# A change to a kernel

A Trainium2 kernel in Tile. Each change is traced through the code before it is run; then its result is given, and at the end why.

## The inputs

From the reference program:

~~~python
kernel_name = 'mk_conv_preact_d2_conv_nhwc64_970ad4'
~~~

The reference program's inputs, by name, type and shape:

~~~text
x: float32 [1, 512, 512, 64]
L0_conv_src_mask: int32 [1, 512]
L0_conv_norm_scale: float32 [64]
L0_conv_norm_bias: float32 [64]
L0_conv_Wl: float32 [64, 128]
L0_conv_bl: float32 [128]
L0_conv_Wr: float32 [64, 128]
L0_conv_br: float32 [128]
L0_conv_Wlg: float32 [64, 128]
L0_conv_blg: float32 [128]
L0_conv_Wrg: float32 [64, 128]
L0_conv_brg: float32 [128]
L0_conv_Wog: float32 [64, 128]
L0_conv_bog: float32 [128]
L0_conv_out_norm_scale: float32 [128]
L0_conv_out_norm_bias: float32 [128]
L0_conv_Wo: float32 [128, 64]
L0_conv_bo: float32 [64]
L1_conv_src_mask: int32 [1, 512]
L1_conv_norm_scale: float32 [64]
L1_conv_norm_bias: float32 [64]
L1_conv_Wl: float32 [64, 128]
L1_conv_bl: float32 [128]
L1_conv_Wr: float32 [64, 128]
L1_conv_br: float32 [128]
L1_conv_Wlg: float32 [64, 128]
L1_conv_blg: float32 [128]
L1_conv_Wrg: float32 [64, 128]
L1_conv_brg: float32 [128]
L1_conv_Wog: float32 [64, 128]
L1_conv_bog: float32 [128]
L1_conv_out_norm_scale: float32 [128]
L1_conv_out_norm_bias: float32 [128]
L1_conv_Wo: float32 [128, 64]
L1_conv_bo: float32 [64]
~~~

## The kernel

This version passes the check below.

~~~python
from contextlib import ExitStack
import concourse.bass as bass
import concourse.tile as tile
from concourse import mybir
from concourse._compat import with_exitstack
from concourse.masks import make_identity
F32 = mybir.dt.float32
I32 = mybir.dt.int32
AF = mybir.ActivationFunctionType
ALU = mybir.AluOpType
AX = mybir.AxisListType
PSUM = bass.MemoryType.PSUM
DRAM = bass.MemoryType.DRAM
P = 128
WIN = 4
NEAR = 2 * WIN + 1
S = 64
JC = 128
JW = 16
JU = 8
JQ = 4
NU = JC // JU
HB = 8
HA = 16
NA = 3
NB = 32
GN_EPS = 1e-5
LN_EPS = 1e-6
_NAMES = [
    "src_mask", "norm_scale", "norm_bias", "Wl", "bl", "Wr", "br", "Wlg", "blg", "Wrg", "brg",
    "Wog", "bog", "out_norm_scale", "out_norm_bias", "Wo", "bo",
]
def col(v: bass.AP) -> bass.AP:
    return v.rearrange("(p o) -> p o", o=1)
def row(v: bass.AP) -> bass.AP:
    return v.rearrange("(o n) -> o n", o=1)
def mid(v: bass.AP, n: int) -> bass.AP:
    p, c = v.shape
    return v.unsqueeze(1).broadcast_to([p, n, c])
def last(v: bass.AP, n: int) -> bass.AP:
    p, c = v.shape
    return v.unsqueeze(2).broadcast_to([p, c, n])
class Block:
    def __init__(self, s: int, lo: int, hi: int):
        self.s, self.lo, self.hi, self.m = s, lo, hi, hi - lo
def row_blocks(n: int) -> list:
    step = S - 2 * WIN
    starts = list(range(0, n - S, step)) + [n - S]
    blocks, done = [], 0
    for s in starts:
        hi = S if s + S == n else S - WIN
        blocks.append(Block(s, done - s, hi))
        done = s + hi
    return sorted(blocks, key=lambda b: b.m)
@with_exitstack
def tile_two_banded_layers(
    ctx: ExitStack,
    tc: tile.TileContext,
    x: bass.AP,
    layers: list,
    out: bass.AP,
):
    nc = tc.nc
    _, L, _, D = x.shape
    H = layers[0]["Wl"].shape[1]
    x, out = x[0], out[0]
    G = D // 2
    blocks = row_blocks(L)
    LH = L // 2
    const = ctx.enter_context(tc.tile_pool(name="const", bufs=1))
    sm = ctx.enter_context(tc.tile_pool(name="sm", bufs=2))
    dram = ctx.enter_context(tc.tile_pool(name="dram", bufs=1, space=DRAM))
    ps2 = ctx.enter_context(tc.tile_pool(name="ps2", bufs=2, space=PSUM))
    first = ctx.enter_context(ExitStack())
    ps = first.enter_context(tc.tile_pool(name="ps", bufs=3, space=PSUM))
    psa = first.enter_context(tc.tile_pool(name="psa", bufs=1, space=PSUM))
    mid_x = dram.tile([L, L, D], F32, name="mid_x")
    slab = S * (S + 2 * WIN) * HA
    size = H // HA * slab
    left_of = dram.tile([len(blocks), size], F32, name="left_of")
    ident = const.tile([P, P], F32, name="ident")
    make_identity(nc, ident)
    all_ones = const.tile([P, P], F32, name="all_ones")
    nc.vector.memset(all_ones, 1.0)
    ones_row = const.tile([1, P], F32, name="ones_row")
    nc.vector.memset(ones_row, 1.0)
    same = const.tile([P, D], F32, name="same")
    nc.vector.tensor_tensor(same, ident[:, :D], ident[:, D:], ALU.add)
    pair = const.tile([P, G], F32, name="pair")
    nc.vector.tensor_reduce(pair, same.rearrange("p (g t) -> p g t", t=2), AX.X, ALU.add)
    nc.vector.tensor_scalar(
        same.rearrange("p (g t) -> p g t", t=2), last(pair, 2), 1.0 / (2.0 * L * L), None, ALU.mult
    )
    def one_bank():
        return ps.tile([P, 512], F32, tag="ps", name="bank")
    def two_banks():
        return ps2.tile([P, 1024], F32, tag="ps2", name="banks")
    def rsqrt(o: bass.AP, v: bass.AP, vec=nc.vector, e=nc.vector):
        p, n = v.shape
        t, u = (
            sm.tile([P, 3 * NB], F32, tag=f"rsqrt{i}", name="rsqrt", bufs=1)[:p, :n]
            for i in range(2)
        )
        vec.tensor_scalar(
            o.bitcast(I32), v.bitcast(I32), -0.5, float(0x5F3759DF), ALU.mult, ALU.add
        )
        e.tensor_tensor(t, o, o, ALU.mult)
        e.tensor_tensor(t, t, v, ALU.mult)
        e.tensor_scalar(u, t, -10.0 / 3.0, None, ALU.add)
        e.tensor_tensor(t, t, u, ALU.mult)
        e.tensor_scalar(t, t, 5.0, None, ALU.add)
        e.tensor_tensor(o, o, t, ALU.mult)
        e.tensor_tensor(t, o, o, ALU.mult)
        e.tensor_tensor(t, t, v, ALU.mult)
        e.tensor_scalar(t, t, -27.0 / 1024.0, 0.5625, ALU.mult, ALU.add)
        e.tensor_tensor(o, o, t, ALU.mult)
    PARTS = (
        ("right", 2 * H), ("left", 2 * H), ("gate", H), ("Wo", D), ("ob", 1), ("add", 2 * D),
        ("m", LH), ("m2", LH), ("near", NEAR * JQ),
    )
    n_pack = sum(n for _, n in PARTS)
    def views(pack: bass.AP) -> dict:
        r, at = {}, 0
        for nm, n in PARTS:
            r[nm] = pack[:, at : at + n]
            at += n
        return r
    def runs(n0: int, n1: int):
        n = n0
        while n < n1:
            r, k = divmod(n, NEAR)
            m = min(NEAR - k, n1 - n)
            yield n - n0, r, k, m
            n += m
    def strided(v: bass.AP, at: int, *dims) -> bass.AP:
        return bass.AP(tensor=v.tensor, offset=v.offset + at, ap=[list(d) for d in dims])
    def fetch_layer(i: int, w: dict, tmp) -> dict:
        def new(nm: str, shape: list, dt=F32):
            f[nm] = tmp.tile(shape, dt, name=f"{nm}_{i}")
            return f[nm]
        f = {}
        load = nc.scalar.dma_start
        new("raw", [P, 5 * H])
        new("ns", [P, 1])
        new("nb", [P, 1])
        for e in range(2):
            part = slice(e * D, (e + 1) * D)
            for n, nm in enumerate(("r", "rg", "l", "lg", "og")):
                load(f["raw"][part, n * H : (n + 1) * H], w[f"W{nm}"])
            load(f["ns"][part], col(w["norm_scale"]))
            load(f["nb"][part], col(w["norm_bias"]))
        new("brow", [1, 5 * H])
        for n, nm in enumerate(("r", "rg", "l", "lg", "og")):
            load(f["brow"][:, n * H : (n + 1) * H], row(w[f"b{nm}"]))
        load(new("osc", [H, 1]), col(w["out_norm_scale"]))
        load(new("obr", [H, 1]), col(w["out_norm_bias"]))
        load(new("wo", [H, D]), w["Wo"])
        load(new("bo", [1, D]), row(w["bo"]))
        load(new("mi", [1, L], I32), w["src_mask"])
        load(new("mq", [P, JQ], I32), w["src_mask"][0].rearrange("(q r) -> q r", r=JQ))
        nc.gpsimd.memset(new("ci", [P, JQ, NEAR], I32), 0)
        load(f["ci"][1 : P - 1], strided(w["src_mask"], JQ - WIN, (JQ, P - 2), (1, JQ), (1, NEAR)))
        m = w["src_mask"]
        for r in range(JQ):
            load(f["ci"][:1, r, WIN - r :], m[:, : NEAR - WIN + r])
            load(f["ci"][P - 1 :, r, : NEAR - 1 - r], m[:, L - NEAR + 1 + r :])
        return f
    def solve_layer(i: int, f: dict, r: dict, tmp, half: bass.AP):
        raw, brow = f["raw"], f["brow"]
        nc.vector.tensor_scalar(brow, brow, 1.0 / D, None, ALU.mult)
        hb = tmp.tile([P, P], F32, tag="hb", name=f"hb{i}")
        nc.vector.tensor_scalar(hb, half, f["nb"], None, ALU.mult)
        aug = tmp.tile([P, 5 * H], F32, tag="aug", name=f"aug{i}")
        nc.vector.tensor_scalar(aug, raw, f["ns"], None, ALU.mult)
        for nm, lo, hi in (("right", 0, 2), ("left", 2, 4), ("gate", 4, 5)):
            lo, hi = lo * H, hi * H
            pm = one_bank()[:, : hi - lo]
            nc.tensor.matmul(pm, lhsT=half, rhs=aug[:, lo:hi], start=True, stop=True)
            pb = one_bank()[:, : hi - lo]
            nc.tensor.matmul(pb, lhsT=hb, rhs=raw[:, lo:hi], start=True, stop=False)
            nc.tensor.matmul(pb, lhsT=ones_row, rhs=brow[:, lo:hi], start=False, stop=True)
            nc.vector.tensor_tensor(r[nm], aug[:, lo:hi], pm, ALU.subtract)
            nc.vector.tensor_tensor(r[nm], r[nm], pb, ALU.add)
        osc = f["osc"]
        tiny = tmp.tile([H, 1], F32, tag="tiny", name=f"tiny{i}")
        nc.vector.tensor_tensor(tiny, osc, osc, ALU.mult)
        nc.vector.tensor_scalar(tiny, tiny, 1e-37, None, ALU.is_lt)
        keep_os = tmp.tile([H, 1], F32, tag="keep_os", name=f"keep_os{i}")
        nc.vector.tensor_scalar(keep_os, tiny, -1.0, 1.0, ALU.mult, ALU.add)
        nc.vector.tensor_tensor(osc, osc, keep_os, ALU.mult)
        nc.vector.tensor_scalar(tiny, tiny, 1e-18, None, ALU.mult)
        nc.vector.tensor_tensor(osc, osc, tiny, ALU.add)
        inv = tmp.tile([H, 1], F32, tag="inv", name=f"inv{i}")
        nc.vector.reciprocal(inv, osc)
        nc.vector.tensor_tensor(r["ob"], f["obr"], inv, ALU.mult)
        nc.vector.tensor_scalar(r["Wo"], f["wo"], osc, None, ALU.mult)
        pb = one_bank()
        nc.tensor.matmul(pb[:, :D], lhsT=ones_row, rhs=f["bo"], start=True, stop=True)
        add = r["add"].rearrange("p (t c) -> p t c", c=D)
        nc.vector.tensor_copy(add[:, 0, :], pb[:, :D])
        mf = tmp.tile([1, L], F32, tag="mf", name=f"mf{i}")
        nc.vector.tensor_copy(mf, f["mi"])
        pm = one_bank()
        nc.tensor.matmul(pm[:, :L], lhsT=ones_row, rhs=mf, start=True, stop=True)
        for e in range(2):
            part = slice(e * S, (e + 1) * S)
            for o in range(2):
                to = r["m"][part].rearrange("p (c n o k) -> p o c n k", n=JC // 4, o=2, k=2)[:, o]
                of = pm[part, e * LH : (e + 1) * LH].rearrange(
                    "p (c n k o) -> p o c n k", n=JC // 4, o=2, k=2
                )[:, o]
                q = JW // 4
                nc.vector.tensor_copy(to[:, :, :q], of[:, :, JC // 4 - q :])
                nc.vector.tensor_copy(to[:, :, q:], of[:, :, : JC // 4 - q])
        nc.vector.tensor_tensor(r["m2"], r["m"], r["m"], ALU.mult)
        nc.vector.tensor_copy(r["near"].rearrange("p (r k) -> p r k", k=NEAR), f["ci"])
        mq = tmp.tile([P, JQ], F32, tag="mqf", name=f"mqf{i}")
        nc.vector.tensor_copy(mq, f["mq"])
        nc.vector.tensor_tensor(mq, mq, mq, ALU.mult)
        near = r["near"].rearrange("p (r k) -> p r k", k=NEAR)
        nc.vector.tensor_tensor(near, near, last(mq, NEAR), ALU.mult)
    def shifted(i: int, r: dict, tmp):
        add = r["add"].rearrange("p (t c) -> p t c", c=D)
        if i == 0:
            bias = tmp.tile([P, G], F32, name="bias")
            nc.vector.tensor_reduce(
                bias, add[:, 0, :].rearrange("p (g t) -> p g t", t=2), AX.X, ALU.add
            )
            nc.vector.scalar_tensor_tensor(bias, bias, 0.5, total, ALU.mult, ALU.add)
            spread(shift, bias)
        op = ALU.add if i else ALU.subtract
        nc.vector.tensor_tensor(add[:, 0, :], add[:, 0, :], shift, op)
        nc.vector.tensor_copy(add[:, 1, :], add[:, 0, :])
    def spread(o: bass.AP, v: bass.AP):
        nc.vector.tensor_copy(o.rearrange("p (g t) -> p g t", t=2), last(v, 2))
    ga = const.tile([P, D], F32, name="ga")
    gb = const.tile([P, D], F32, name="gb")
    shift = const.tile([P, D], F32, name="shift")
    total = const.tile([P, G], F32, name="total")
    fewer = const.tile([P, 2 * D], F32, name="fewer")
    def group_affine(mean: bass.AP, var: bass.AP, pool):
        ve = pool.tile([P, D], F32, name="g_ve")
        nc.vector.tensor_scalar(ve, var, GN_EPS, None, ALU.add)
        rsqrt(ga, ve)
        nc.vector.scalar_tensor_tensor(gb, mean, -1.0, ga, ALU.mult, ALU.mult)
    def input_stats(meanwhile):
        flat = x.rearrange("h w c -> (h w) c").rearrange("(p n) c -> p n c", p=P)
        per = L * L // P
        nt = min(128, per)
        n_t = per // nt
        with tc.tile_pool(name="gnx", bufs=3) as gx, tc.tile_pool(name="gns", bufs=1) as gs:
            st = gs.tile([P, G, n_t, 6], F32, name="gn_st")
            for t in range(n_t):
                xt = gx.tile([P, nt, D], F32, name="gn_x")
                en.sync.dma_start(xt, flat[:, t * nt : (t + 1) * nt, :])
                for g in range(G):
                    en.vector.bn_stats(st[:, g, t, :], xt[:, :, 2 * g : 2 * g + 2])
                meanwhile(t)
            parts = st.rearrange("p g t (s k) -> p g (t s) k", k=3)
            nm = 2 * n_t
            mean = gs.tile([P, G], F32, name="gn_mean")
            own = gs.tile([P, G], F32, name="gn_own")
            between = gs.tile([P, G], F32, name="gn_between")
            off = gs.tile([P, G, nm], F32, name="gn_off")
            nc.vector.tensor_reduce(mean, parts[:, :, :, 1], AX.X, ALU.add)
            nc.vector.tensor_scalar(mean, mean, 1.0 / nm, None, ALU.mult)
            nc.vector.tensor_tensor(off, parts[:, :, :, 1], last(mean, nm), ALU.subtract)
            nc.vector.tensor_reduce(own, parts[:, :, :, 2], AX.X, ALU.add)
            nc.vector.tensor_tensor(off, off, off, ALU.mult)
            nc.vector.tensor_reduce(between, off, AX.X, ALU.add)
            nc.vector.scalar_tensor_tensor(own, own, 1.0 / nt, between, ALU.mult, ALU.add)
            pm = one_bank()
            nc.tensor.matmul(pm[:, :G], lhsT=all_ones, rhs=mean, start=True, stop=True)
            tot = total
            nc.vector.tensor_scalar(tot, pm[:, :G], 1.0 / P, None, ALU.mult)
            dev = gs.tile([P, G], F32, name="gn_dev")
            nc.vector.tensor_tensor(dev, mean, tot, ALU.subtract)
            nc.vector.tensor_tensor(dev, dev, dev, ALU.mult)
            nc.vector.scalar_tensor_tensor(dev, own, 1.0 / nm, dev, ALU.mult, ALU.add)
            pv = one_bank()
            nc.tensor.matmul(pv[:, :G], lhsT=all_ones, rhs=dev, start=True, stop=True)
            var = gs.tile([P, G], F32, name="gn_var")
            nc.vector.tensor_scalar(var, pv[:, :G], 1.0 / P, None, ALU.mult)
            mc = gs.tile([P, D], F32, name="gn_mc")
            vc = gs.tile([P, D], F32, name="gn_vc")
            spread(mc, tot)
            spread(vc, var)
            group_affine(mc, vc, gs)
    pack = const.tile([P, n_pack], F32, name="pack")
    spare = dram.tile([P, n_pack], F32, name="spare")
    w = views(pack)
    class InOrder:
        def __init__(self, engine):
            self.engine = engine
        def __getattr__(self, name: str):
            f = getattr(self.engine, name)
            return lambda *a, **k: tc.keep_in_program_order(f(*a, **k))
    class en:
        tensor, vector, scalar, gpsimd, sync = map(
            InOrder, (nc.tensor, nc.vector, nc.scalar, nc.gpsimd, nc.sync)
        )
    zp = ctx.enter_context(tc.tile_pool(name="zp", bufs=12))
    class Unit:
        def __init__(self, at: int, blk: Block = None, j: int = 0, near: int = None):
            self.at, self.blk, self.j, self.near = at, blk, j, near
    def load(src: bass.AP, u: Unit):
        u.z = zp.tile([P, JU, D], F32, tag="z", name="z")
        if u.near is None:
            rows = slice(u.blk.s, u.blk.s + S)
            for e, j in enumerate((u.j, LH + u.j)):
                en.sync.dma_start(u.z[e * S : (e + 1) * S], src[rows, j : j + JU, :])
            return
        spans = [(0, u.near, u.near + JU)]
        if u.near + JU > NEAR * JQ:
            spans = [(o, u.near, u.near + JQ) for o in range(0, JU, JQ)]
        for o0, n0, n1 in spans:
            for o, r, k, m in runs(n0, n1):
                z = u.z[:, o0 + o : o0 + o + m, :].rearrange("q m c -> q (m c)")
                at, q0, q1 = r * (L + 1) + k - WIN, 0, P
                pieces = []
                if r == 0 and k < WIN:
                    q0, g = 1, min(m, WIN - k)
                    pieces = [(0, 0, g, 0), (0, g, m, at + g)]
                if r == JQ - 1 and k + m > WIN + 1:
                    q1, g = P - 1, max(0, WIN + 1 - k)
                    end = (P - 1) * JQ * (L + 1) + at
                    pieces = [(P - 1, 0, g, end), (P - 1, g, m, L * L - m)]
                en.sync.dma_start(
                    z[q0:q1],
                    strided(
                        src, (q0 * JQ * (L + 1) + at) * D, (JQ * (L + 1) * D, q1 - q0), (1, m * D)
                    ),
                )
                for q, g0, g1, a in pieces:
                    if g0 < g1:
                        en.sync.dma_start(
                            z[q : q + 1, g0 * D : g1 * D],
                            strided(src, a * D, (D, 1), (1, (g1 - g0) * D)),
                        )
    def affine(u: Unit, engine):
        engine.tensor_tensor(u.z, u.z, mid(ga, JU), ALU.mult)
        engine.tensor_tensor(u.z, u.z, mid(gb, JU), ALU.add)
    def inner_stats(u: Unit, st: bass.AP, k: int):
        en.vector.bn_stats(st[:, k, :], u.z[:, 2 * k : 2 * k + 2, :].rearrange("p t c -> p c t"))
    def inner_norm(u: Unit):
        z = u.z.rearrange("p (k t) c -> p k t c", t=2)
        m = u.mean.unsqueeze(3).broadcast_to([P, JU // 2, 2, D])
        en.gpsimd.tensor_tensor(z, z, m, ALU.subtract)
        en.gpsimd.tensor_tensor(u.z, u.z, last(u.rs, D), ALU.mult)
    def transposed(u: Unit):
        if u.near is None and u.at > NU:
            u.pt = [two_banks().rearrange("c (n x) -> c n x", n=2)[:, :, : JU // 2 * S]]
            halves = [u.pt[0][:, n] for n in range(2)]
        else:
            halves = [one_bank()[:, : JU // 2 * S] for n in range(2)]
            u.pt = [h.unsqueeze(1) for h in halves]
        for k in range(JU // 2):
            for n in range(2):
                part = slice(n * S, (n + 1) * S)
                en.tensor.transpose(
                    halves[n][:, k * S : (k + 1) * S],
                    u.z[part, 2 * k : 2 * k + 2, :].rearrange("p j c -> p (j c)"),
                    ident[part, part],
                )
    def kept(u: Unit):
        u.t = ztp.tile([P, JU // 2, P], F32, tag="zT", name="zT")
        to = u.t.rearrange("c k (n p) -> c n k p", n=2)
        for n, pt in enumerate(u.pt):
            en.scalar.activation(
                to[:, n : n + pt.shape[1]], pt.rearrange("c n (k p) -> c n k p", p=S),
                AF.Identity, bias=1.0,
            )
        if u.near is None:
            en.sync.dma_start(later[u.at], u.t)
    def place(k: int, e: int) -> int:
        return k // 2 * 4 + 2 * e + k % 2
    def projected(u: Unit, q: int, w: bass.AP):
        pr = two_banks().rearrange("p (e k h) -> p e k h", e=2, k=JQ // 2)
        for k in range(JQ // 2):
            for e in range(2):
                part = slice(e * D, (e + 1) * D)
                en.tensor.matmul(
                    pr[:, e, k, :], lhsT=u.t[part, q // 2 + k, :], rhs=w[part],
                    start=True, stop=True,
                )
        return pr
    def right(u: Unit, q: int, w: dict):
        pr = projected(u, q, w["right"]).rearrange("p e k h -> p (e k) h")
        sg = wk.tile([P, JQ, H], F32, tag="sg", name="sg", bufs=2)
        en.scalar.activation(sg, pr[:, :, H:], AF.Sigmoid)
        en.vector.tensor_tensor(
            RO[:, :, u.c + q : u.c + q + JQ, :],
            pr[:, :, :H].rearrange("p j (h t) -> p h j t", t=2),
            sg.rearrange("p j (h t) -> p h j t", t=2), ALU.mult,
        )
    def left(u: Unit, q: int, w: dict):
        n0 = u.near + q
        pr = projected(u, q, w["left"])
        sg = wk.tile([P, JQ, H], F32, tag="sg", name="sg", bufs=2)
        sl = sg.rearrange("p j h -> p (j h)").rearrange("p (s j x) -> p s j x", j=JQ, x=HA)
        sv = sl.rearrange("p s (k e) x -> p e k s x", e=2)
        for e in range(2):
            en.scalar.activation(
                sv[:, e], pr[:, e, :, H:].rearrange("p k (s x) -> p k s x", x=HA), AF.Sigmoid
            )
        near = w["near"][:, n0 : n0 + JQ].unsqueeze(1).unsqueeze(3)
        en.gpsimd.tensor_tensor(sl, sl, near.broadcast_to([P, H // HA, JQ, HA]), ALU.mult)
        for e in range(2):
            en.vector.tensor_tensor(
                sv[:, e], pr[:, e, :, :H].rearrange("p k (s x) -> p k s x", x=HA), sv[:, e],
                ALU.mult,
            )
        for o, r, k, m in runs(n0, n0 + JQ):
            for n, b in enumerate(blocks):
                q0 = b.s // JQ
                at = n * size + (r * (S + 2 * WIN + 1) + k) * HA
                en.sync.dma_start(
                    strided(
                        left_of, at, (JQ * (S + 2 * WIN + 1) * HA, S // JQ), (slab, H // HA),
                        (1, m * HA),
                    ),
                    sl[q0 : q0 + S // JQ, :, o : o + m, :].rearrange("q s j x -> q s (j x)"),
                )
    def take_left(n: int, h: int) -> bass.AP:
        A = lp.tile([P, S, HA], F32, tag="A", name="A")
        at = n * size + h * slab + WIN * HA
        for e in range(2):
            en.sync.dma_start(
                A[e * S : (e + 1) * S].rearrange("p i h -> p (i h)"),
                strided(left_of, at, ((S + 2 * WIN) * HA, S), (1, S * HA)),
            )
        return A
    def mix(c: int, A: bass.AP, h0: int):
        j0 = c % 2 * (JC - JW)
        R = RO[:, :, j0 : j0 + JC, :]
        pb = two_banks()
        ph = pb.rearrange("i (h j) -> i h j", j=JC)
        for turn in range(2):
            for h in range(HB // 2):
                for e in range(2):
                    part = slice(e * S, (e + 1) * S)
                    hh = (turn ^ e) * (HB // 2) + h
                    en.tensor.matmul(
                        ph[part, hh, :], lhsT=A[part, :, h0 % HA + hh],
                        rhs=R[part, (h0 + hh) // 2, :, hh % 2],
                        start=True, stop=True,
                    )
        q = HB // 4
        for n in range(2):
            o = R[:, h0 // 2 + n * q : h0 // 2 + (n + 1) * q]
            v = pb.rearrange("i (h t j) -> i h j t", t=2, j=JC)[:, n * q : (n + 1) * q]
            if n == 0:
                en.scalar.copy(o, v)
            else:
                en.vector.tensor_copy(o, v)
    class Out:
        def __init__(self, blk: Block, u: Unit, m: int):
            self.blk, self.at, self.j, self.c, self.m = blk, u.at, u.j, u.c, m
    def out_stats(o: Out, st: bass.AP, k: int):
        en.vector.bn_stats(
            st[:, k, :],
            RO[:, :, o.c + 2 * k : o.c + 2 * k + 2, :].rearrange("p h j t -> p h t j"),
        )
    def solve(w: dict, ins: list, outs: list, sti, sto):
        ni, no = len(ins) * JU, len(outs) * JU
        v = sm.tile([P, 3 * NB], F32, tag="var", name="var", bufs=1)[:, : ni + no]
        r = sm.tile([P, 3 * NB], F32, tag="rs", name="rs", bufs=3)[:, : ni + no]
        if ni:
            en.vector.tensor_scalar(
                v[:, :ni].rearrange("p (k t) -> p k t", t=2), sti[:, : ni // 2, 2::3],
                1.0 / D, LN_EPS, ALU.mult, ALU.add,
            )
            for n, u in enumerate(ins):
                u.rs = r[:, n * JU : (n + 1) * JU]
        if no:
            js = slice(outs[0].m, outs[0].m + no)
            vo = v[:, ni:]
            en.vector.scalar_tensor_tensor(
                vo.rearrange("p (k t) -> p k t", t=2), sto[:, :, 2::3], 1.0 / H,
                w["m2"][:, js].rearrange("p (k t) -> p k t", t=2), ALU.mult, ALU.mult,
            )
            en.vector.tensor_scalar(vo, vo, LN_EPS, None, ALU.add)
            nm = sm.tile([P, NB], F32, tag="nm", name="nm")[:, :no]
            en.vector.tensor_scalar(
                nm.rearrange("p (k t) -> p k t", t=2), sto[:, :, 1::3], -1.0, None, ALU.mult
            )
        rsqrt(r, v, en.vector, en.gpsimd)
        if no:
            ro = r[:, ni:]
            en.gpsimd.tensor_tensor(ro, ro, w["m"][:, js], ALU.mult)
            en.gpsimd.tensor_tensor(nm, nm, ro, ALU.mult)
            for n, o in enumerate(outs):
                o.rs, o.nm = ro[:, n * JU : (n + 1) * JU], nm[:, n * JU : (n + 1) * JU]
    def norm(o: Out):
        o.on = onp.tile([P, JU, H], F32, tag="on", name="on")
        for j in range(JU):
            en.scalar.activation(
                o.on[:, j, :].rearrange("p (h t) -> p h t", t=2), RO[:, :, o.c + j, :],
                AF.Identity, bias=o.nm[:, j : j + 1], scale=o.rs[:, j : j + 1],
            )
    def recall(o: Out):
        o.t = ztg.tile([P, JU // 2, P], F32, tag="zg", name="zg")
        en.sync.dma_start(o.t, later[o.at])
    def gates(o: Out, w: dict):
        b = o.blk
        n = 2 * JQ * b.m
        pgs = [one_bank()[:, :n].rearrange("h (k p) -> h k p", p=b.m) for e in range(2)]
        for e, pg in enumerate(pgs):
            part = slice(e * D, (e + 1) * D)
            en.tensor.matmul(
                pg, lhsT=w["gate"][part],
                rhs=o.t[part].rearrange("c k (e p) -> c (k e) p", e=2)[:, :, b.lo : b.hi],
                start=True, stop=True,
            )
        g = gp.tile([H, 4 * JQ * (S - WIN)], F32, tag="gate", name="gate")
        for e, pg in enumerate(pgs):
            en.scalar.activation(
                g[:, e * n : (e + 1) * n].rearrange("h (k p) -> h k p", p=b.m), pg, AF.Sigmoid
            )
        o.g = g[:, : 2 * n].rearrange("h (x n p) -> h n x p", n=2, p=b.m)
    def turned(o: Out, w: dict):
        b = o.blk
        pts = [one_bank().rearrange("h (x p) -> h x p", p=S) for n in range(2)]
        for e in range(2):
            for k in range(JQ):
                for n, pt in enumerate(pts):
                    part = slice(n * S, (n + 1) * S)
                    en.tensor.transpose(
                        pt[:, e * JQ + k, :], o.on[part, place(k, e), :], ident[part, part]
                    )
        for n, pt in enumerate(pts):
            en.vector.scalar_tensor_tensor(
                ZH[(2 * o.n + n) % len(ZH)][:, :, : b.m], pt[:, :, b.lo : b.hi], w["ob"],
                o.g[:, n], ALU.add, ALU.mult,
            )
    def rows_of(v: bass.AP, o: Out, e: int):
        b, j = o.blk, e * LH + o.j
        return v[b.s + b.lo : b.s + b.hi, j : j + JU, :].rearrange("p (k t) c -> p k (t c)", t=2)
    def fetch(src: bass.AP, o: Out, w: dict, n: int):
        o.n, o.xr = n, XR[n % len(XR)]
        for e in range(2):
            en.sync.dma_start(o.xr[e * S : e * S + o.blk.m, :, 1 : 1 + 2 * D], rows_of(src, o, e))
    def biased(o: Out, w: dict, stats: bool):
        n = S + o.blk.m
        f = o.xr[:n, :, 1 : 1 + 2 * D]
        add = fewer if stats and o.blk.m < S - WIN else w["add"]
        en.gpsimd.tensor_tensor(f, f, mid(add[:n], JU // 2), ALU.add)
    def end(dst: bass.AP, o: Out, w: dict):
        m = o.blk.m
        po = one_bank().rearrange("i (j c) -> i j c", c=D)
        for k in range(JQ):
            for e in range(2):
                for n in range(2):
                    en.tensor.matmul(
                        po[n * S : (n + 1) * S, 2 * k + e, :],
                        lhsT=ZH[(2 * o.n + n) % len(ZH)][:, e * JQ + k, :], rhs=w["Wo"],
                        start=True, stop=True,
                    )
        f = o.xr[: S + m, :, 1 : 1 + 2 * D]
        en.vector.tensor_tensor(
            f, po[: S + m].rearrange("i (k t) c -> i k (t c)", t=2), f, ALU.add
        )
        for e in range(2):
            en.sync.dma_start(rows_of(dst, o, e), o.xr[e * S : e * S + m, :, 1 : 1 + 2 * D])
    def sums(o: Out, first: bool, final: bool):
        n = S + o.blk.m
        for k in range(JU // 2):
            for t in range(2):
                en.tensor.matmul(
                    acc[t * D : (t + 1) * D], lhsT=o.xr[:n, k, 1 + t * D : 1 + (t + 1) * D],
                    rhs=o.xr[:n, k, t * (D + 1) : (t + 1) * (D + 1)],
                    start=first and k == 0, stop=final and k == JU // 2 - 1,
                )
    def layer(src: bass.AP, dst: bass.AP, w: dict, stats: bool, then=None):
        per = LH // JC
        n_chunks = len(blocks) * per
        LAG = NU + 14
        own = NU - JW // JU
        units, outs, lefts, mixes, looks, slabs = {}, {}, {}, {}, {}, {}
        free = NA * [NU - 2]
        look = [n for n, k in zip(range(10, 25), (5, 5, 6, 3, 3, 3, 7) + 8 * (4,)) for _ in range(k)]
        for c in range(n_chunks):
            b, t0 = blocks[c // per], (c + 1) * NU
            for k in range(NU):
                t = c * NU + k
                units[t] = u = Unit(t, blk=b, j=c % per * JC + k * JU)
                j = k * JU if c % 2 == 0 else (JC + k * JU if k < own else JC - JW + (k - own) * JU)
                u.c = j
            for f in range(NU):
                o = outs[c * NU + LAG + f] = Out(
                    b, units[c * NU + (f + own) % NU], c % per * JC + f * JU
                )
                for k in range(JU // 2):
                    looks.setdefault(t0 + look[f * (JU // 2) + k], []).append((o, k))
            step = [t0 + n for n, k in enumerate((2, 1, 2, 2, 1, 2, 1, 2, 2, 1)) for _ in range(k)]
            for n, t in enumerate(step):
                mixes.setdefault(t, []).append((c, n * HB))
            for h in range(H // HA):
                slabs.setdefault(free[-NA], []).append((c, h))
                free.append(step[(h + 1) * (HA // HB) - 1] + 1)
        for n in range(0, NEAR * JQ, JU):
            t = 3 + n // JU * 2
            lefts[t] = Unit(t, near=n)
        first_t, last_t = min(outs), max(outs)
        def inputs(t: int) -> list:
            return [d[t] for d in (units, lefts) if t in d]
        loads, affines, inners = {}, {}, {}
        count = [1, 1, 2, 1, 2, 1, 1, 2, 1, 1, 1, 0, 1, 1, 0, 0]
        ahead = {}
        done = -4 - NU
        for t in range(-7 - NU, n_chunks * NU):
            for _ in range(1 if 0 <= t < NU else count[t % NU]):
                ahead[done + 7] = t
                done += 1
        for t in range(n_chunks * NU):
            for u in inputs(t):
                loads.setdefault(ahead[t] - 2, []).append(u)
                affines.setdefault(ahead[t], []).append(u)
                inners.setdefault(ahead[t] + 1, []).append((t, u))
        early = [u for t in sorted(loads) for u in loads[t] if u.near is None and u.at < 7]
        for u in early:
            load(src, u)
        yield
        A, sti, sto, then_affine = {}, {}, None, []
        for t in range(min(loads), last_t + 3):
            if then and t == max(units) + 2:
                then()
            for u in loads.get(t, []):
                if u not in early:
                    load(src, u)
            if t + 1 in outs:
                fetch(src, outs[t + 1], w, t + 1)
            for c, h in slabs.get(t, []):
                A[c, h] = take_left(c // per, h)
            if t + 2 in outs:
                recall(outs[t + 2])
            looking = []
            for o, k in looks.get(t, []):
                if sto is None:
                    sto = sm.tile([P, NB // 2, 6], F32, tag="sto", name="sto"), []
                st, os = sto
                if k == 0:
                    os.append(o)
                n = (len(os) - 1) * (JU // 2)
                looking.append((o, st[:, n : n + JU // 2, :], k))
            for v in looking[:3]:
                out_stats(*v)
            for u in affines.pop(t, []):
                affine(u, en.vector if u.at < NU + 4 else en.gpsimd)
            if t % 4 == 0 and t > NU:
                then_affine = affines.pop(t + 1, [])
            todo = []
            for at, u in inners.get(t, []):
                key = (at + 1) // 4
                if key not in sti:
                    sti[key] = sm.tile([P, 3 * NB // 4, 6], F32, tag="sti", name="sti", bufs=3), []
                st, us = sti[key]
                n = len(us) * (JU // 2)
                u.mean = st[:, n : n + JU // 2, 1::3]
                todo += [(u, st[:, n : n + JU // 2, :], k) for k in range(JU // 2)]
                us.append(u)
            if t in units:
                right(units[t], 0, w)
            for v in looking[3:5]:
                out_stats(*v)
            if t in outs:
                gates(outs[t], w)
            if t in units:
                right(units[t], JQ, w)
            if t in lefts:
                for q in range(0, min(JU, NEAR * JQ - lefts[t].near), JQ):
                    left(lefts[t], q, w)
            for u in inputs(t + 2):
                inner_norm(u)
            if t in outs:
                turned(outs[t], w)
            for u in inputs(t + 1):
                transposed(u)
                kept(u)
            if t in outs:
                biased(outs[t], w, stats)
            for v in looking[5:]:
                out_stats(*v)
            for v in todo:
                inner_stats(*v)
            if t - 1 in outs:
                end(dst, outs[t - 1], w)
            if stats and t - 2 in outs:
                sums(outs[t - 2], t - 2 == first_t, t - 2 == last_t)
            if t % 4 == 0:
                st, us = sti.pop((t + 4) // 4, (None, []))
                so, os = sto or (None, [])
                sto = None
                for u in then_affine:
                    affine(u, en.gpsimd)
                then_affine = []
                if us or os:
                    solve(w, us, os, st, so)
            if t + 1 in outs:
                norm(outs[t + 1])
            for n, (c, h0) in enumerate(mixes.get(t, [])):
                mix(c, A[c, h0 // HA], h0)
    class Slices:
        def __init__(self, t: bass.AP):
            self.t, self.at = t.rearrange("p j h -> p (j h)"), 0
        def tile(self, shape: list, dtype, name: str, tag: str = None) -> bass.AP:
            n = shape[1] * (shape[2] if len(shape) > 2 else 1)
            v = self.t[:, self.at : self.at + n]
            self.at += n
            return v.rearrange("p (i c) -> p i c", i=shape[1]) if len(shape) > 2 else v
    def mid_stats(sm):
        sums = sm.tile([P, 2], F32, tag="t_sums", name="t_sums")
        sq = sm.tile([P, D], F32, tag="t_sq", name="t_sq")
        for t, at in enumerate((0, D)):
            part, c = slice(t * D, (t + 1) * D), slice(1 - t, 1 - t + D)
            nc.vector.tensor_copy(sums[part, 0:1], acc[part, at : at + 1])
            nc.vector.tensor_tensor(sq[part], acc[part, c], ident[part, part], ALU.mult)
        nc.vector.tensor_reduce(sums[:, 1:2], sq, AX.X, ALU.add)
        rhs = sm.tile([P, 2, D], F32, tag="t_rhs", name="t_rhs")
        for i in range(2):
            nc.vector.tensor_scalar(rhs[:, i, :], same, sums[:, i : i + 1], None, ALU.mult)
        pm = one_bank()[:, : 2 * D]
        nc.tensor.matmul(
            pm, lhsT=all_ones, rhs=rhs.rearrange("p i c -> p (i c)"), start=True, stop=True
        )
        ev = sm.tile([P, 2 * D], F32, tag="t_ev", name="t_ev")
        nc.vector.tensor_copy(ev, pm)
        var = sm.tile([P, D], F32, tag="t_var", name="t_var")
        nc.vector.tensor_tensor(var, ev[:, :D], ev[:, :D], ALU.mult)
        nc.vector.tensor_tensor(var, ev[:, D:], var, ALU.subtract)
        nc.vector.tensor_scalar(var, var, 0.0, None, ALU.max)
        group_affine(ev[:, :D], var, sm)
    two = layer(mid_x, out, w, False)
    one = layer(x, mid_x, w, True, lambda: next(two))
    with tc.tile_pool(name="setup", bufs=1) as tmp:
        half = tmp.tile([P, P], F32, name="half")
        nc.vector.memset(half, 0.0)
        for e in range(2):
            nc.vector.memset(half[e * D : (e + 1) * D, e * D : (e + 1) * D], 1.0 / D)
        nothing = tmp.tile([P, S * (S + 2 * WIN) // 2], F32, name="nothing")
        nc.gpsimd.memset(nothing, 0.0)
        got = [fetch_layer(i, v, tmp) for i, v in enumerate(layers)]
        later_pack = tmp.tile([P, n_pack], F32, name="later_pack")
        def meanwhile(t: int):
            if t in (7, 11):
                i = int(t == 11)
                solve_layer(i, got[i], (w, views(later_pack))[i], tmp, half)
        input_stats(meanwhile)
        next(one)
        z = left_of.rearrange("b (p n) -> (b p) n", n=S * (S + 2 * WIN) // 2)
        for n in range(0, z.shape[0], P):
            en.sync.dma_start(z[n : n + P], nothing[: min(P, z.shape[0] - n)])
        for i, r in enumerate((w, views(later_pack))):
            shifted(i, r, tmp)
        nc.scalar.dma_start(spare, later_pack)
        nc.vector.tensor_copy(fewer, w["add"])
        for to, m in ((fewer, S - 2 * WIN), (w["add"], S - WIN)):
            for e in range(2):
                nc.scalar.dma_start(to[e * S + m : (e + 1) * S], nothing[: S - m, : 2 * D])
    keep = ctx.enter_context(tc.tile_pool(name="keep", bufs=1))
    RO = keep.tile([P, H // 2, 2 * JC - JW, 2], F32, name="RO")
    XR = [keep.tile([P, JU // 2, 2 * D + 2], F32, name=f"XR{i}") for i in range(4)]
    for t in XR:
        nc.vector.memset(t, 0.0)
        for at in (0, 2 * D + 1):
            nc.vector.memset(t[:, :, at : at + 1], 1.0)
    ZH = [keep.tile([H, 2 * JQ, S], F32, name=f"ZH{i}") for i in range(4)]
    for t in ZH:
        nc.gpsimd.memset(t, 0.0)
    acc = psa.tile([P, 512], F32, name="acc")[:, : D + 1]
    later = dram.tile([len(blocks) * LH // JU, P, JU // 2, P], F32, name="later")
    ztp = ctx.enter_context(tc.tile_pool(name="ztp", bufs=2))
    ztg = ctx.enter_context(tc.tile_pool(name="ztg", bufs=2))
    lp = ctx.enter_context(tc.tile_pool(name="lp", bufs=NA))
    wk = ctx.enter_context(tc.tile_pool(name="wk", bufs=3))
    onp = ctx.enter_context(tc.tile_pool(name="onp", bufs=1))
    gp = ctx.enter_context(tc.tile_pool(name="gp", bufs=1))
    next(one, None)
    nc.sync.dma_start(pack, spare)
    mid_stats(Slices(onp.tile([P, JU, H], F32, tag="on", name="on")))
    first.close()
    ps = ctx.enter_context(tc.tile_pool(name="ps_all", bufs=4, space=PSUM))
    next(two, None)
_INS = ["x"] + [f"L{i}_conv_{n}" for i in range(2) for n in _NAMES]
def build(arrays):
    import concourse.bacc as _bacc
    nc = _bacc.Bacc("TRN2", target_bir_lowering=False, num_devices=1)
    aps = {}
    for name in _INS:
        a = arrays[f"in_{name}_dram"]
        aps[name] = nc.dram_tensor(
            f"in_{name}_dram", a.shape, mybir.dt.from_np(a.dtype), kind="ExternalInput"
        ).ap()
    out = nc.dram_tensor("out_0_dram", aps["x"].shape, F32, kind="ExternalOutput").ap()
    layers = [{n: aps[f"L{i}_conv_{n}"] for n in _NAMES} for i in range(2)]
    with tile.TileContext(nc) as tc:
        tile_two_banded_layers(tc, aps["x"], layers, out)
    return nc
def kernel(**inputs):
    import numpy as _np
    from concourse.bass_utils import run_bass_kernel_spmd as _run
    arrays = {f"in_{n}_dram": _np.ascontiguousarray(inputs[n]) for n in _INS}
    nc = build(arrays)
    r = _run(nc, [arrays], core_ids=[0])
    return r.results[0]["out_0_dram"]
~~~

## The check

Each version is built for the chip and then run in the instruction-level simulator with its race detector on. The run must end, and the outputs must be finite and agree with the reference within bounds. A version can fail by a data race, a semaphore race, a deadlock, NaN or inf, wrong values, a read of memory that it has not written, or a refusal by the build. The simulator fills memory that was never written with NaN and refuses most reads of bytes that still belong to an earlier tile. Tile gives a tile its slot at its first write; tiles of one tag take their slots in the order in which the code first writes them, while other ready work may be reordered; a deadlock over slots is found when the kernel is built.

## Change 1, to the kernel above

~~~diff
--- before.py
+++ after.py
@@ -75,8 +75,8 @@
     ps = first.enter_context(tc.tile_pool(name="ps", bufs=3, space=PSUM))
     psa = first.enter_context(tc.tile_pool(name="psa", bufs=1, space=PSUM))
     mid_x = dram.tile([L, L, D], F32, name="mid_x")
-    slab = S * (S + 2 * WIN) * HA
-    size = H // HA * slab
+    span = 2 * (S + 2 * WIN)
+    size = S * H // 2 * span
     left_of = dram.tile([len(blocks), size], F32, name="left_of")
     ident = const.tile([P, P], F32, name="ident")
     make_identity(nc, ident)
@@ -363,15 +363,18 @@
                     ident[part, part],
                 )
     def kept(u: Unit):
-        u.t = ztp.tile([P, JU // 2, P], F32, tag="zT", name="zT")
-        to = u.t.rearrange("c k (n p) -> c n k p", n=2)
+        u.t = ztp.tile([P, JU // 2, P + S], F32, tag="zT", name="zT")
+        to = u.t.rearrange("c k (n p) -> c n k p", n=3)
         for n, pt in enumerate(u.pt):
             en.scalar.activation(
                 to[:, n : n + pt.shape[1]], pt.rearrange("c n (k p) -> c n k p", p=S),
                 AF.Identity, bias=1.0,
             )
         if u.near is None:
-            en.sync.dma_start(later[u.at], u.t)
+            en.scalar.activation(
+                to[:, 2], u.pt[0][:, 0].rearrange("c (k p) -> c k p", p=S), AF.Identity, bias=1.0
+            )
+            en.sync.dma_start(later[u.at], u.t[:, :, :P])
     def place(k: int, e: int) -> int:
         return k // 2 * 4 + 2 * e + k % 2
     def projected(u: Unit, q: int, w: bass.AP):
@@ -380,12 +383,25 @@
             for e in range(2):
                 part = slice(e * D, (e + 1) * D)
                 en.tensor.matmul(
-                    pr[:, e, k, :], lhsT=u.t[part, q // 2 + k, :], rhs=w[part],
+                    pr[:, e, k, :], lhsT=u.t[part, q // 2 + k, :P], rhs=w[part],
                     start=True, stop=True,
                 )
         return pr
+    def crossed(u: Unit, q: int, w: bass.AP):
+        pr = two_banks().rearrange("p (e k h) -> p e k h", e=2, k=JQ // 2)
+        for k in range(JQ // 2):
+            for s in range(2):
+                for e in range(2):
+                    part = slice(e * D, (e + 1) * D)
+                    en.tensor.matmul(
+                        pr[:, e, k, :].rearrange("p (g s x) -> p g s x", g=2, s=2)[:, :, s],
+                        lhsT=u.t[part, q // 2 + k, s * S : s * S + P],
+                        rhs=w[part].rearrange("c (g s x) -> c g s x", g=2, s=2)[:, :, s],
+                        start=True, stop=True,
+                    )
+        return pr
     def right(u: Unit, q: int, w: dict):
-        pr = projected(u, q, w["right"]).rearrange("p e k h -> p (e k) h")
+        pr = crossed(u, q, w["right"]).rearrange("p e k h -> p (e k) h")
         sg = wk.tile([P, JQ, H], F32, tag="sg", name="sg", bufs=2)
         en.scalar.activation(sg, pr[:, :, H:], AF.Sigmoid)
         en.vector.tensor_tensor(
@@ -397,59 +413,64 @@
         n0 = u.near + q
         pr = projected(u, q, w["left"])
         sg = wk.tile([P, JQ, H], F32, tag="sg", name="sg", bufs=2)
-        sl = sg.rearrange("p j h -> p (j h)").rearrange("p (s j x) -> p s j x", j=JQ, x=HA)
-        sv = sl.rearrange("p s (k e) x -> p e k s x", e=2)
+        sv = sg.rearrange("p (k e) h -> p e k h", e=2)
         for e in range(2):
-            en.scalar.activation(
-                sv[:, e], pr[:, e, :, H:].rearrange("p k (s x) -> p k s x", x=HA), AF.Sigmoid
-            )
-        near = w["near"][:, n0 : n0 + JQ].unsqueeze(1).unsqueeze(3)
-        en.gpsimd.tensor_tensor(sl, sl, near.broadcast_to([P, H // HA, JQ, HA]), ALU.mult)
+            en.scalar.activation(sv[:, e], pr[:, e, :, H:], AF.Sigmoid)
+        near = w["near"][:, n0 : n0 + JQ]
+        en.gpsimd.tensor_tensor(sg, sg, last(near, H), ALU.mult)
         for e in range(2):
             en.vector.tensor_tensor(
-                sv[:, e], pr[:, e, :, :H].rearrange("p k (s x) -> p k s x", x=HA), sv[:, e],
-                ALU.mult,
-            )
-        for o, r, k, m in runs(n0, n0 + JQ):
-            for n, b in enumerate(blocks):
-                q0 = b.s // JQ
-                at = n * size + (r * (S + 2 * WIN + 1) + k) * HA
+                L9[:, :, n0 + e : n0 + JQ : 2, :],
+                pr[:, e, :, :H].rearrange("p k (h t) -> p h k t", t=2),
+                sv[:, e].rearrange("p k (h t) -> p h k t", t=2), ALU.mult,
+            )
+        for r in range(JQ):
+            if n0 < (r + 1) * NEAR <= n0 + JQ:
+                for n, b in enumerate(blocks):
+                    q0 = b.s // JQ
+                    at = n * size + r * (H // 2 * span + 2)
+                    en.sync.dma_start(
+                        strided(
+                            left_of, at, (JQ * (H // 2 * span + 2), S // JQ), (span, H // 2),
+                            (1, 2 * NEAR),
+                        ),
+                        L9[q0 : q0 + S // JQ, :, r * NEAR : (r + 1) * NEAR, :].rearrange(
+                            "q h k t -> q h (k t)"
+                        ),
+                    )
+    def take_left(n: int, h: int) -> bass.AP:
+        A = lp.tile([P, HA // 2, S, 2], F32, tag="A", name="A")
+        q = HA // 4
+        for e in range(2):
+            for s in range(2):
                 en.sync.dma_start(
+                    A[e * S : (e + 1) * S, s * q : (s + 1) * q].rearrange("p h i t -> p h (i t)"),
                     strided(
-                        left_of, at, (JQ * (S + 2 * WIN + 1) * HA, S // JQ), (slab, H // HA),
-                        (1, m * HA),
+                        left_of, n * size + (s * H // 4 + h * q) * span + 2 * WIN,
+                        (H // 2 * span, S), (span, q), (1, 2 * S),
                     ),
-                    sl[q0 : q0 + S // JQ, :, o : o + m, :].rearrange("q s j x -> q s (j x)"),
                 )
-    def take_left(n: int, h: int) -> bass.AP:
-        A = lp.tile([P, S, HA], F32, tag="A", name="A")
-        at = n * size + h * slab + WIN * HA
-        for e in range(2):
-            en.sync.dma_start(
-                A[e * S : (e + 1) * S].rearrange("p i h -> p (i h)"),
-                strided(left_of, at, ((S + 2 * WIN) * HA, S), (1, S * HA)),
-            )
         return A
     def mix(c: int, A: bass.AP, h0: int):
         j0 = c % 2 * (JC - JW)
-        R = RO[:, :, j0 : j0 + JC, :]
+        q = HB // 4
+        R = RO.rearrange("p (s h) j t -> p s h j t", s=2)[:, :, h0 // 4 : h0 // 4 + q, j0 : j0 + JC]
+        L = A.rearrange("p (s h) i t -> p s h i t", s=2)[:, :, h0 % HA // 4 : h0 % HA // 4 + q]
         pb = two_banks()
-        ph = pb.rearrange("i (h j) -> i h j", j=JC)
-        for turn in range(2):
-            for h in range(HB // 2):
-                for e in range(2):
-                    part = slice(e * S, (e + 1) * S)
-                    hh = (turn ^ e) * (HB // 2) + h
-                    en.tensor.matmul(
-                        ph[part, hh, :], lhsT=A[part, :, h0 % HA + hh],
-                        rhs=R[part, (h0 + hh) // 2, :, hh % 2],
-                        start=True, stop=True,
-                    )
-        q = HB // 4
-        for n in range(2):
-            o = R[:, h0 // 2 + n * q : h0 // 2 + (n + 1) * q]
-            v = pb.rearrange("i (h t j) -> i h j t", t=2, j=JC)[:, n * q : (n + 1) * q]
-            if n == 0:
+        ph = pb.rearrange("i (s h t j) -> i s h t j", s=2, h=q, t=2)
+        for h in range(q):
+            for t in range(2):
+                for s in range(2):
+                    for e in range(2):
+                        part, to = (slice(n * S, (n + 1) * S) for n in (e, e ^ s))
+                        en.tensor.matmul(
+                            ph[to, s, h, t, :], lhsT=L[part, s, h, :, t], rhs=R[part, s, h, :, t],
+                            start=True, stop=True,
+                        )
+        for s in range(2):
+            o = R[:, s]
+            v = ph[:, s].rearrange("i h t j -> i h j t")
+            if s == 0:
                 en.scalar.copy(o, v)
             else:
                 en.vector.tensor_copy(o, v)
@@ -759,6 +780,7 @@
                 nc.scalar.dma_start(to[e * S + m : (e + 1) * S], nothing[: S - m, : 2 * D])
     keep = ctx.enter_context(tc.tile_pool(name="keep", bufs=1))
     RO = keep.tile([P, H // 2, 2 * JC - JW, 2], F32, name="RO")
+    L9 = RO[:, :, 2 * JC - JW - NEAR * JQ :, :]
     XR = [keep.tile([P, JU // 2, 2 * D + 2], F32, name=f"XR{i}") for i in range(4)]
     for t in XR:
         nc.vector.memset(t, 0.0)
~~~

### Trace

1. Hunks in order.
- `slab` is replaced by `span = 144`. `size` becomes `S*H//2*span`, for DRAM `left_of`.
- `kept`: tag `zT` widens from P to P+S columns. One more ScalarE activation copies half 0 into slot 2. The `later` store takes `[:P]`.
- `projected` reads `:P`. The new `crossed` issues 8 matmuls per `two_banks` tile, with strided PSUM output. `right` calls it.
- `left` writes its product into `L9` and stores it per r.
- `take_left`: A becomes [P, 8, 64, 2], loaded by 4 DMAs.
- `mix`: new head choice, output partitions `e ^ s`, banks chosen by s.
- `L9` is a view of RO.

2. Shapes. `ident[:, :D] + ident[:, D:]` gives D=64. `pr` is 1024 = 2·2·2H, so H=128. `mq` is [P, JQ], so L=512 and LH=256, per=2. Old size is 8·64·72·16 = 589,824. New size is 64·128//2·144 = 4096·144 = 589,824. The two are equal, so the zero fill from `nothing` still covers all of `left_of`.

3. `kept`. `to` is "c n k p" with n=3. In the two-bank case `u.pt[0]` is [c,2,256] and fills `to[:,0:2]`. In the one-bank case slots 0 and 1 are filled one at a time. `u.pt[0][:,0]` is half 0 in both cases. It is read again by the same engine that just read it, after the transposes, under Tile's dependencies. Near units leave slot 2 unwritten, but `projected` reads only `:P`, and `crossed` runs only for `units`. `recall` still gets [P,4,128]. Growth is 4·64·4 B × 2 bufs = 2 KiB per partition.

4. Space. Is the added 2 KiB fatal? Per partition, in bytes:
- RO 64·240·2·4 = 122,880; XR 8,320; ZH 8,192.
- zp 12·2,048 = 24,576; ztp now 6,144; ztg 4,096; lp 3·4,096 = 12,288.
- wk 4,096; onp 4,096; gp 3,840. These sum to 198,528.
- const: ident, all_ones and ones_row 1,536; same 256; pair 128; ga, gb, shift 768; total 128; fewer 512; pack (256+256+128+64+1+128+256+256+36 = 1,381)·4 = 5,524. Sum 8,852.
- sm: rsqrt 768, var 384, rs 1,152, nm 256, sto 768, sti 1,728. Sum 5,056.

The total is 212,436 B. The Trainium skill page "SBUF — State Buffer" gives about 208 KiB usable, 212,992 B. That leaves a few hundred bytes before padding, so it fits narrowly, with some risk.

5. PSUM banks in `crossed`. Row tile e (operand partitions e·64) writes `pr[:, e]`, which is columns e·512 onward, bank e. The two row tiles never share a bank. Each matmul has start and stop set, and its columns are disjoint (g·128 + s·64, 64 wide, two runs). Nothing accumulates, so clearing the bits loses no data. With s=1, `lhsT` columns 64..192 are half 1 then half 0. Heads 64..127, value and gate alike, therefore hold j-half `n ^ 1` on partition half n. Column 191 is the last one and lies inside P+S=192.

6. PSUM banks in `mix`. q=2, and `ph` is 2·2·2·128, so the bank is s. For (s,e), the row tile is e and the output half is e^s:
- (0,0): bank 0, partitions 0-63.
- (0,1): bank 0, partitions 64-127.
- (1,0): bank 1, partitions 64-127.
- (1,1): bank 1, partitions 0-63.

So `for e in range(2)` is innermost, and consecutive matmuls from row tiles 0 and 1 write the same bank. Each bank × quadrant is written by one row tile only: bank 0 low by row tile 0, bank 0 high by row tile 1, bank 1 high by row tile 0, bank 1 low by row tile 1.

7. Does the old code differ? There hh = (turn^e)·4+h, so the bank was turn^e. Neighbouring matmuls from different row tiles went to different banks. At the turn boundary, (turn 0, h 3, e 1) wrote bank 1 on partitions 64-127, then (turn 1, h 0, e 0) wrote bank 1 on partitions 0-63. That is different row tiles in one bank, back to back, on different quadrants, and it passed. The Trainium skill page "PSUM — Partial Sum Buffer" quotes AWS that row tiles may not share a bank at the same time. Its measured error is for one bank × quadrant, and it says engines are kept apart per bank × quadrant. The new pattern has disjoint quadrants, which `to = e ^ s` with bank s guarantees. The evacuation keeps ScalarE on bank 0 and VectorE on bank 1.

8. Values in `mix`. For s=1, R on partition half e holds j-half e^1. A holds the same data on both halves. The result goes to half e^1, so RO's partition half equals its j-half again, as `out_stats` and `norm` expect. For h0=0, the pairs are s·32+0..1 from slab 0 at local 0..1. For h0=8, the pairs are 2..3 at local 2..3. For h0=120, the pairs are 30..31 from slab 7. That slab holds pairs s·32+28..31, and local 8//4=2..3 gives 30..31. The indices agree.

9. Layout of `left_of`. The write address is row i=4q+r at i·(64·144+2) + hp·144 + 2k + t, so the column is c=i+k. The read is p·9216 + hp·144 + 8 + 2i', so c=i'+4. This is the old band, whose row pitch was 73·16 for writes and 72·16 with offset 4 for reads. The largest c is 63+8=71, below 72. The last address is 63·9216+63·144+143 = size−1. Both layers write the same positions, so the zeros stay. In `L9[:, :, n0+e : n0+4 : 2]`, position 2k+e matches `pr[:, e, k]` and `sv`. `near` multiplies `sg` index (k e) as before.

10. Store timing. n0 runs 0,4,…,32. r=0 (9) fires at n0=8, r=1 (18) at 16, r=2 (27) at 24, r=3 (36) at 32. Each row's nine entries are written by then. lefts sit at t=3,5,7,9,11. The first `take_left` is at t=14.

11. Aliasing of `L9`, which is RO columns 204..239. Could it clobber live data?
- Chunk 0 (t 0..15) writes columns 0..127.
- Chunk 1 writes 128+8k. k=9 covers 200..207 at t=25, well after t=11. Tile orders that write after the store reads of RO.
- `mix` for c=1 reads 112..239 from t=32, after k=0..13 have rewritten 128..239.
- Layer two's main loop runs only after `next(one, None)` finishes, so layer one's last reads of RO (chunk 17 or 19, odd, columns up to 239) come earlier in program order than its `left` writes.
- `L9` is defined before either loop resumes.

No live data is overwritten, and every read has a writer.

12. Weighing. The values, coverage and aliasing all close. The riskiest access is the back-to-back pair of row tiles into one bank in `mix`. It is closed only at quadrant level, by `to = e ^ s` with the bank fixed by s, and a check by whole bank would report it as a race. The second risk is the narrow SBUF margin. The forecast is a pass, with moderate confidence.

Verdict before the run: it passes the check (chance of passing: 60 in 100).

### Result

The version passed the check.

## Why change 1 passed

A near version failed with a data race:

~~~text
PsumBankConflict: PSUM bank conflict (core 0): PE WRITE(banks_2304) and the earlier PE WRITE(banks_2304) both use PSUM bank 1, partitions 0-31, and nothing orders them: the earlier instruction is PE instruction #524 and engine PE is only synchronized with PE instructions through #508. PSUM collision: two Tensor Engine matmuls from different row tiles (stationary operands at SBUF partitions 64 and 0, tiling mode 64x64) write the same PSUM bank quadrant (partitions 0-63 and 0-63) without ordering. The PE array runs different row tiles of one tiling mode concurrently; on trn2 this is NRT error 1004 (PSUM_COLLISION) at 4 or more fp32 columns per matmul and silently wrong sums at 1-2 columns.
[cut]
~~~

From that version to this one:

~~~diff
--- before.py
+++ after.py
@@ -458,19 +458,18 @@
         L = A.rearrange("p (s h) i t -> p s h i t", s=2)[:, :, h0 % HA // 4 : h0 % HA // 4 + q]
         pb = two_banks()
-        ph = pb.rearrange("i (b s t j) -> i b s t j", b=2, s=2, t=2)
-        for turn in range(2):
+        ph = pb.rearrange("i (s h t j) -> i s h t j", s=2, h=q, t=2)
+        for h in range(q):
             for t in range(2):
                 for s in range(2):
                     for e in range(2):
                         part, to = (slice(n * S, (n + 1) * S) for n in (e, e ^ s))
-                        h = turn ^ e
                         en.tensor.matmul(
-                            ph[to, h, s, t, :], lhsT=L[part, s, h, :, t], rhs=R[part, s, h, :, t],
+                            ph[to, s, h, t, :], lhsT=L[part, s, h, :, t], rhs=R[part, s, h, :, t],
                             start=True, stop=True,
                         )
-        for h in range(q):
-            o = R[:, :, h]
-            v = ph[:, h].rearrange("i s t j -> i s j t")
-            if h == 0:
+        for s in range(2):
+            o = R[:, s]
+            v = ph[:, s].rearrange("i h t j -> i h j t")
+            if s == 0:
                 en.scalar.copy(o, v)
             else:
~~~

The most fragile place is `mix`, where row tiles 0 and 64 write one `two_banks` tile and `to` crosses halves through `e ^ s`. The deciding rule comes from the message and agrees with the measurement in the Trainium skill's "PSUM — Partial Sum Buffer": unordered matmuls from different row tiles of one tiling mode must not write the same bank × quadrant.

The line `ph[to, s, h, t, :]` makes s the bank. For fixed s, `e ^ s` differs between the two row tiles, so each bank × partition half has one writer.

The near version took the bank from `h = turn ^ e`. Its last matmul of turn 0 (s=1, e=1) has its operands at partition 64 and writes bank 1, partitions 0-63. The first matmul of turn 1 (s=0, e=0) has its operands at partition 0 and writes the same bank and partitions. This is likely the reported pair: stationary operands at 64 and 0, partitions 0-63 twice.

The original kernel also chose the bank by `turn ^ e`. There `ph[part, hh, :]` kept each row tile on its own partitions.

That page also quotes AWS that different row tiles cannot access the same bank at the same time, which is stricter than the message. The new `mix` does share banks across row tiles; on the chip this was not run.

The trace in hindsight. Steps 6 and 7 decided it: the table of bank and output half for each (s, e) showed one row tile per bank × quadrant. 

Step 11 guessed "chunk 17 or 19". With L=512, `row_blocks` gives 9 blocks and 18 chunks, so the last chunk is 17, odd as the step assumed. Step 7 rested partly on inferring the checker's granularity from the original kernel's turn boundary.

The result settles both doubts of step 12. The checker judges row tiles by bank quadrant, as the near version's message states, and the narrow SBUF margin was enough for the build. Whether the chip tolerates two row tiles in different quadrants of one bank was not run.

To carry over. When a change moves a row-tiled matmul's output partitions away from its operand partitions, tabulate row tile, bank and output quadrant over every trip of all the loops that write one PSUM tile. Confirm that no bank × quadrant receives unordered writes from two row tiles of one tiling mode, including across the boundary of an outer loop that swaps banks.
